# A change to a kernel

A Trainium2 kernel in raw Bass. Each change is traced through the code before it is run; then its result is given, and at the end why.

## The inputs

From the reference program:

~~~python
kernel_name = 'mk_prb_d2_jaxref_r8_6572c2'
~~~

The reference program's inputs, by name, type and shape:

~~~text
L0_attn_u: float32 [2, 1024, 256]
L0_attn_a: float32 [256]
L0_attn_b: float32 [256]
L0_attn_c: float32 [256]
L0_attn_d: float32 [256]
L0_attn_gate_w: float32 [256, 256]
L0_attn_gate_b: float32 [256]
L0_attn_d_lr_u: float32 [256, 4]
L0_attn_d_lr_v: float32 [4, 256]
L0_ffn_W_syn: float32 [1024, 256]
L0_ffn_b_syn: float32 [1024]
L0_ffn_W_out: float32 [256, 1024]
L0_ffn_b_out: float32 [256]
L0_ffn_gamma: float32 [256]
L0_ffn_beta: float32 [256]
L1_attn_Wq: float32 [2048, 256]
L1_attn_Wk: float32 [2048, 256]
L1_attn_Wv: float32 [2048, 256]
L1_attn_Wg: float32 [2048, 256]
L1_attn_Wo: float32 [256, 2048]
L1_attn_Ws1: float32 [16, 256]
L1_attn_Ws2: float32 [1024, 16]
L1_attn_bs2: float32 [1024]
L1_attn_g_norm_weight: float32 [128]
L1_ffn_lut: float32 [16]
L1_ffn_gate_idx: int32 [688, 256]
L1_ffn_up_idx: int32 [688, 256]
L1_ffn_down_idx: int32 [256, 688]
~~~

## The kernel

This version passes the check below. Parts that the changes do not touch are left out, as marked.

~~~python
from contextlib import ExitStack
import numpy as np
import concourse.bass as bass
from concourse import mybir
F32 = mybir.dt.float32
BF16 = mybir.dt.bfloat16
I32 = mybir.dt.int32
ALU = mybir.AluOpType
ACT = mybir.ActivationFunctionType
AX = mybir.AxisListType
P = 128
D = 256
KD = D // P
NB, T = 2, 1024
TILES = NB * T // P
SEQ_TILES = T // P
HEADS, DK, M = 16, 128, 64
GH = 4
GROUPS = HEADS // GH
HD = HEADS * DK
NSYN = 1024
KN = NSYN // P
TOPK = max(1, int(NSYN * (1.0 - 0.9)))
ROUNDS = (TOPK + 7) // 8
INTER = 688
KI = (INTER + P - 1) // P
LAST = INTER - (KI - 1) * P
LUT = 16
LN_EPS = 1e-5
CLAMP = 32.0
QK_SCALE = float(DK) ** -0.5
LOW = -3.0e38
LUT_AT = (0, KD * INTER, 2 * KD * INTER)
LUT_END = LUT_AT[2] + KI * D
ARENA = 12544
MISC = 14
Y_STEPS = 4
N_SOFT = 7
N_TOP = 2 * ROUNDS
LUT_PARTS = ((0, KD * INTER), (KD * INTER, KD * INTER), (2 * KD * INTER, KI * D))
F_PARTS = ((P, 0, 0, 3 * P, 0), (P, 1, 0, 2 * P, 3), (LAST, 1, 2 * P, P, KI - 1))
V_F = 2 * len(F_PARTS)
TOP_HEAD = 17
Z_BANKS = (6, 7)
VZ = GZ = 7
def reached(eng, sem, tile, per_tile, nth):
    value = tile * per_tile + nth
    if isinstance(value, int) and value <= 0:
        return
    eng.wait_ge(sem, value)
def unit(eng, sem, tile, group, nth=1, per_unit=1):
    reached(eng, sem, tile, GROUPS * per_unit, group * per_unit + nth)
def slot(head):
    return 2 * (1 - head % 2) + head // 2
def o_slot(head):
    return 2 * (head % 2) + head // 2
def build(nc, a, out):
    with ExitStack() as ctx:
        def sb(name, shape, dt=F32):
            return ctx.enter_context(nc.sbuf_tensor(name, shape, dt))
        def sem(name):
            return ctx.enter_context(nc.semaphore(name))
        bank = ctx.enter_context(nc.psum_tensor("bank", [P, 8, 512], F32))
# ... lines 64 to 66 left out
        wg = sb("wg", [P, KD, HD])
# ... lines 68 to 81 left out
        ident = sb("ident", [P, P])
# ... lines 83 to 89 left out
        s_qk = sb("s_qk", [P, HEADS * M])
        s_v = sb("s_v", [P, HEADS // 2, DK])
        csum = sb("csum", [P, HEADS * M])
        zbuf = sb("zbuf", [P, 2, NSYN])
        z = zbuf[:, 0, :]
        zw = zbuf[:, 1, :]
# ... lines 96 to 112 left out
        arena = sb("arena", [P, ARENA])
        used = [0]
        def cut(words):
            v = arena[:, used[0]:used[0] + words]
            used[0] += words
            return v
        hT = cut(1024).rearrange("p (k t) -> p k t", k=KN)
# ... lines 120 to 123 left out
        v_sb = cut(1024).rearrange("p (b n) -> p b n", b=2)
        es = cut(512).rearrange("p (b n) -> p b n", b=2)
# ... lines 126 to 135 left out
        sg = cut(1024).rearrange("p (b n) -> p b n", b=2)
# ... lines 137 to 163 left out
        xy_dram = nc.dram_tensor("xy_scratch", (TILES * P, D), F32, kind="Internal").ap()
# ... lines 165 to 205 left out
        z_sb = sem("z_sb")
# ... lines 207 to 209 left out
        z_hc = sem("z_hc")
# ... lines 211 to 216 left out
        reset_qk = sem("reset_qk")
        reset_v = sem("reset_v")
# ... lines 219 to 225 left out
        c_v = sem("c_v")
        p_s = sem("p_s")
        v_sc = sem("v_sc")
        c_es = sem("c_es")
        p_g = sem("p_g")
        c_th = sem("c_th")
        v_sg = sem("v_sg")
# ... lines 233 to 235 left out
        c_cs = sem("c_cs")
# ... lines 237 to 241 left out
        p_ok = sem("p_ok")
        p_su = sem("p_su")
        v_su = sem("v_su")
        v_soft = sem("v_soft")
# ... lines 246 to 251 left out
        c_o = sem("c_o")
# ... lines 253 to 255 left out
        v_og = sem("v_og")
        p_ogT = sem("p_ogT")
        c_ogT = sem("c_ogT")
        p_s2 = sem("p_s2")
        v_s2 = sem("v_s2")
# ... lines 261 to 268 left out
        def apart(eng):
            eng.sem_inc(spare, 1)
        def tiles(eng, step):
            for g in range(GROUPS):
                step(0, g)
            with eng.Fori(1, TILES - 2) as i:
                for g in range(GROUPS):
                    step(i, g)
            for i in (TILES - 2, TILES - 1):
                for g in range(GROUPS):
                    step(i, g)
            step(TILES, 0)
            step(TILES, 1)
        def has_before(i):
            return not isinstance(i, int) or i > 0
        def parts(i, g):
            if not isinstance(i, int):
                return (True,) * 6
            n, end = GROUPS * i + g, GROUPS * TILES
            return 0 <= n < end, n + 1 < end, 0 < n <= end, 1 < n <= end + 1, i + 1 < TILES, i + 2 < TILES
# ... lines 289 to 331 left out
            def load_x(j):
                reached(sp, z_xn, j, 1, 0)
                sp.dma_start(x_in[:], a["u"][bass.ds(j * P, P), :]).then_inc(l_x, 16)
            def load_xy(j):
                reached(sp, z_g, j, GZ, -2)
                sp.dma_start(xy_in[:], xy_dram[bass.ds(j * P, P), :]).then_inc(l_xy, 16)
            def step(i, g):
                now, nxt, prv, prv2, tile1, tile2 = parts(i, g)
                if g == 0 and tile2:
                    load_x(i + 2)
                if g == 1 and has_before(i):
                    reached(sp, v_fin, i, 1, 0)
                    sp.dma_start(out[bass.ds((i - 1) * P, P), :], o_fin[:]).then_inc(st_out, 16)
                if g == 2 and tile2:
                    load_xy(i + 2)
# ... lines 347 to 353 left out
        def _(pe):
            def mm(o, lhsT, rhs, start, stop):
                return pe.matmul(o, lhsT, rhs, start=start, stop=stop)
# ... lines 357 to 369 left out
            for n in range(8):
                e, c = n // 4, n % 4
                pe.wait_ge(c_xn, 8 if n == 0 else 8)
                for k in range(KD):
                    ins = mm(bank[:, n, :], gate_wT[:, k, e * P:(e + 1) * P], xnT_all[:, k, c * 512:(c + 1) * 512], k == 0, k == KD - 1)
# ... lines 375 to 393 left out
            def l0_xnT(j):
                reached(pe, z_xn, j, 1, 1)
                for k in range(KD):
                    ins = pe.transpose(bank[:, 5, k * P:(k + 1) * P], xn[:, k * P:(k + 1) * P], ident[:])
                ins.then_inc(z_t, 1)
            def l0_z(j):
                reached(pe, z_part, j, 5, 5)
                for c in range(2):
                    n = 0
                    for s in range(3):
                        for k in range(KD):
                            ins = mm(bank[:, Z_BANKS[c], :], x_part[:, s, k * P:(k + 1) * P], t_syn[:, k, c * 512:(c + 1) * 512], n == 0, n == 5)
                            n += 1
                    ins.then_inc(z_mm, 1)
            def l0_hT(j):
                reached(pe, z_hid, j, 1, 1)
                for n in range(KN):
                    ins = pe.transpose(bank[:, n // 4, (n % 4) * P:(n % 4 + 1) * P], zw[:, n * P:(n + 1) * P], ident[:])
                ins.then_inc(z_hT, 1)
            def l0_out(j):
                reached(pe, z_hc, j, 1, 1)
                for n in range(KN):
                    ins = mm(bank[:, 3, 0:D], hT[:, n, :], t_out[:, n, :], n == 0, n == KN - 1)
                ins.then_inc(z_out, 1)
            def l0_xT(j):
                reached(pe, z_v, j, VZ, VZ)
                for k in range(KD):
                    ins = pe.transpose(bank[:, 3, k * P:(k + 1) * P], norm[:, k * P:(k + 1) * P], ident[:])
                ins.then_inc(z_x2t, 1)
# ... lines 423 to 425 left out
            for n, (at, w) in enumerate(LUT_PARTS):
                first = 0 if n % 2 == 0 else 3
                pe.wait_ge(v_lut, 9)
                if n == 0:
                    pe.wait_ge(z_sb, 0 + 2)
                if n == 2:
                    pe.wait_ge(c_lut, 3)
# ... lines 433 to 451 left out
            def project(o, w, g):
                for k in range(KD):
                    ins = mm(o, xT[:, k, :], w[:, k, g * 512:(g + 1) * 512], k == 0, k == KD - 1)
                return ins
            def step(i, g):
                now, nxt, prv, prv2, tile1, tile2 = parts(i, g)
                n1, p1, p2 = (g + 1) % GROUPS, (g - 1) % GROUPS, (g - 2) % GROUPS
                if now:
# ... lines 460 to 468 left out
                    mm(bank[:, 3, 0:256], tri[:], es[:, g % 2, :], True, False)
                    mm(bank[:, 3, 0:256], last_row[:], csum[:, g * 256:(g + 1) * 256], False, True).then_inc(p_cs, 1)
                if prv:
                    unit(pe, v_soft, i, g - 1, N_SOFT, N_SOFT)
# ... lines 473 to 496 left out
                    ins.then_inc(p_down, 1)
                if g == 0 and now:
                    ffn(w_gate, 0, p_gate)
                if g == 1 and tile1:
                    l0_hT(i + 1)
                if g == 3 and now:
                    ffn(w_up, 0, p_up)
                    if tile1:
# ... lines 505 to 531 left out
                if nxt:
                    if g == 0:
                        reached(pe, v_f, i, V_F, V_F // 2)
                    if g == 1 and tile1:
                        reached(pe, z_hc, i + 1, 1, 1)
                    if g == 3:
                        reached(pe, v_f, i, V_F, V_F)
                    project(bank[:, 0, :], wq, n1)
                    project(bank[:, 1, :], wk, n1).then_inc(p_qk, 1)
                if now:
                    unit(pe, v_a, i, g)
                    unit(pe, v_su, i, g - GROUPS)
                    for h in range(GH):
                        s = (GH * g + h) * M
                        mm(bank[:, 4, h * M:(h + 1) * M], am[:, h * P:(h + 1) * P], es[:, g % 2, h * M:(h + 1) * M], True, False)
                        ins = mm(bank[:, 4, h * M:(h + 1) * M], qkT[:, h * P:(h + 1) * P], s_qk[:, s:s + M], False, True)
                    ins.then_inc(p_ok, 1)
                    unit(pe, v_w2, i, g - 1)
                    for h in range(GH):
                        ins = mm(bank[:, 5, h * M:(h + 1) * M], qk[:, 512 + h * P:512 + (h + 1) * P], es[:, g % 2, h * M:(h + 1) * M], True, True)
                    ins.then_inc(p_su, 1)
                if prv:
# ... lines 554 to 558 left out
                        unit(pe, c_v, i, g)
                    else:
                        unit(pe, c_v, i, g - 1)
                    if g == 2 and tile2:
                        reached(pe, z_sb, i + 2, 2, 2)
                    for h in range(GH):
                        lo, q, w = (h % 2) * M, h // 2, slot(h) * P
                        o = bank[:, 6 + h % 2, q * P:(q + 1) * P]
                        mm(o, wm[:, w:w + P], v_sb[:, p1 % 2, h * P:(h + 1) * P], True, False)
                        ins = mm(o, pT[lo:lo + M, q * P:(q + 1) * P], s_v[lo:lo + M, 2 * p1 + q, :], False, True)
                    ins.then_inc(p_o, 1)
                    if now:
                        unit(pe, v_su, i, g)
                    for h in range(GH):
                        lo, q = (h % 2) * M, h // 2
                        ins = mm(bank[lo:lo + M, 5, q * P:(q + 1) * P], es[:, p1 % 2, h * M:(h + 1) * M], v_sb[:, p1 % 2, h * P:(h + 1) * P], True, True)
                    ins.then_inc(p_s2, 1)
                if nxt:
                    if g == 3:
                        reached(pe, c_s1, i + 1, 1, 1)
                    elif g == -1:
                        reached(pe, c_s1, i, 1, 1)
                    else:
                        unit(pe, c_esT, i, g)
                    mm(bank[:, 3, 0:256], s16[:], ws2[:, n1 * 256:(n1 + 1) * 256], True, True).then_inc(p_s, 1)
                    if prv:
                        unit(pe, c_o, i, g - 1, 2, 2)
                    if g == -1:
                        reached(pe, z_sb, 1, 2, 2)
                    project(bank[:, 7, :], wv, n1).then_inc(p_v, 1)
                    if now:
                        unit(pe, v_soft, i, g, 1, N_SOFT)
                    project(bank[:, 4, :], wg, n1).then_inc(p_g, 1)
                if g == 0 and tile2:
                    if prv:
                        unit(pe, v_s2, i, g - 1)
                    else:
                        unit(pe, v_su, i, g)
                    l0_xnT(i + 2)
                if g == 1:
                    if tile1:
                        unit(pe, v_sc, i, g + 1)
                        l0_out(i + 1)
                    if tile2:
                        unit(pe, c_o, i, g - 1, 2, 2)
                        unit(pe, c_v, i, g + 1)
                        l0_z(i + 2)
            def ffn(w, first, done):
                for c in range(KI):
                    r = P if c < KI - 1 else LAST
                    for k in range(KD):
                        ins = mm(bank[0:r, first + c // 3, (c % 3) * P:(c % 3 + 1) * P], w[:, k, c * P:c * P + r], xT[:, k, :], k == 0, k == KD - 1)
                ins.then_inc(done, 1)
# ... lines 612 to 614 left out
        def _(act):
            def copy(o, i_, scale=1.0):
                return act.activation(o, i_, ACT.Copy, scale=scale)
            for n in range(8):
                act.wait_ge(t_xn, n + 1)
                if n == 0:
                    act.wait_ge(ld_misc, 16 * MISC)
                copy(xnT_all[:, n // 4, (n % 4) * 512:(n % 4 + 1) * 512], bank[:, n, :]).then_inc(c_xn, 1)
            act.activation(aa, cols[:, 0, :], ACT.Tanh).then_inc(c_aa, 1)
            for n in range(8):
                e = n // 4
# ... lines 626 to 628 left out
            act.wait_ge(t_lr, 1)
            copy(r42, bank[0:4, 0, 0:NB]).then_inc(c_lr, 1)
            def l0_xnT(j):
                reached(act, z_t, j, 1, 1)
                reached(act, z_part, j, 5, 0)
                copy(xnT[:], bank[:, 5, 0:D]).then_inc(z_c, 1)
            def l0_hT(j):
                reached(act, z_hT, j, 1, 1)
                copy(hT, bank[:, 0:2, :]).then_inc(z_hc, 1)
            def l0_xT(j):
                reached(act, z_x2t, j, 1, 1)
                reached(act, p_up, j, 1, 0)
                copy(xT[:], bank[:, 3, 0:D]).then_inc(z_x2, 1)
            l0_xnT(0)
            for n, (at, w) in enumerate(LUT_PARTS):
                act.wait_ge(t_hot, LUT * (n + 1))
                for c in range(3):
                    lo, hi = c * 512, min(w, (c + 1) * 512)
                    copy(w_lut[:, at + lo:at + hi], bank[:, (0 if n % 2 == 0 else 3) + c, 0:hi - lo], 0.5 if n == 2 else 1.0).then_inc(c_lut, 1)
            l0_hT(0)
            l0_xT(0)
            l0_xnT(1)
            def step(i, g):
                now, nxt, prv, prv2, tile1, tile2 = parts(i, g)
                p1 = (g - 1) % GROUPS
                if now:
                    unit(act, p_qkT, i, g)
                    unit(act, p_ok, i, g - 1)
                    copy(qkT[:, 0:512], bank[:, 0, :]).then_inc(c_qkT, 1)
                    copy(qkT[:, 512:1024], bank[:, 1, :]).then_inc(c_qkT, 1)
                    unit(act, p_cs, i, g)
                    copy(csum[:, g * 256:(g + 1) * 256], bank[:, 3, 0:256]).then_inc(c_cs, 1)
                if prv:
                    unit(act, p_pT, i, g - 1)
                    unit(act, p_o, i, g - 2)
                    copy(pT, bank[:, 5, 0:256]).then_inc(c_pT, 1)
                if prv2:
                    unit(act, p_ogT, i, g - 2)
                    unit(act, p_wo, i, g - 3)
                    copy(ogT, bank[:, 6, :]).then_inc(c_ogT, 1)
                if now:
                    unit(act, p_esT, i, g)
                    unit(act, p_w2, i, g - 2)
                    copy(esT[:, g % 2, :], bank[:, 3, 0:256]).then_inc(c_esT, 1)
                if g == 0 and now:
                    reached(act, p_gate, i, 1, 1)
                    reached(act, p_down, i, 1, 0)
                    for r, b, lo, w, k0 in F_PARTS:
                        act.activation(f_th[0:r, k0:k0 + w // P, :].rearrange("p k t -> p (k t)"), bank[0:r, b, lo:lo + w],
                                       ACT.Tanh, scale=0.5).then_inc(c_fth, 1)
                if g == 1 and tile1:
                    l0_hT(i + 1)
                if g == 3 and tile1:
                    l0_xT(i + 1)
                if (g == 3 and tile1) or g == -1:
                    reached(act, p_s1, i + 1 if g == 3 else i, 1, 1)
                    unit(act, p_s, i, g)
                    copy(s16[0:16, :], bank[0:16, 3, 0:P]).then_inc(c_s1, 1)
                if now:
                    unit(act, v_soft, i, g, 3, N_SOFT)
                    act.activation(ox, ox, ACT.Exp).then_inc(c_soft, 1)
                if prv:
                    unit(act, p_o, i, g - 1)
                    unit(act, v_oss, i, g - 2)
                    unit(act, p_ogT, i, g - 2)
                    act.activation(osq, bank[:, 6:8, 0:256], ACT.Square).then_inc(c_o, 1)
                    copy(o_sb, bank[:, 6:8, 0:256]).then_inc(c_o, 1)
                if nxt:
                    unit(act, v_sc, i, g + 1)
                    act.activation(es[:, (g + 1) % 2, :], es[:, (g + 1) % 2, :], ACT.Exp).then_inc(c_es, 1)
                    unit(act, p_v, i, g + 1)
                    unit(act, p_s2, i, g - 1)
                    copy(v_sb[:, (g + 1) % 2, :], bank[:, 7, :]).then_inc(c_v, 1)
                    unit(act, p_g, i, g + 1)
                    unit(act, v_og, i, g - 1)
                    act.activation(sg[:, (g + 1) % 2, :], bank[:, 4, :], ACT.Tanh, scale=0.5).then_inc(c_th, 1)
                if g == 0 and tile2:
                    l0_xnT(i + 2)
            step(0, -1)
            tiles(act, step)
        @block.vector
        def _(dve):
# ... lines 711 to 714 left out
            dve.wait_ge(ld_misc, 16 * MISC)
            dve.tensor_copy(ident_b[:], ident[:]).then_inc(v_const, 1)
            n = 0
            for t in range(TILES):
# ... lines 719 to 724 left out
            for t in range(TILES):
                ts(xn_all[:, t, :], x_all[:, t, :], mean1[:, t, 0:1], rstd1[:, t:t + 1], ALU.subtract, ALU.mult).then_inc(v_xn, 1)
            dve.wait_ge(ld_syn, 32)
            out_flat = t_out[:, :, :].rearrange("p k n -> p (k n)")
            syn_flat = zbuf[:, :, :].rearrange("p a n -> p (a n)")
            dve.tensor_reduce(scales[:, 0:1], syn_flat, AX.X, ALU.add, apply_absolute_value=True).then_inc(v_tern, 1)
            dve.tensor_reduce(scales[:, 1:2], out_flat, AX.X, ALU.add, apply_absolute_value=True).then_inc(v_tern, 1)
            dve.wait_ge(t_tern, 1)
            ts(scales[:, 2:4], bank[:, 0, 0:2], 1.0 / (NSYN * D), None, ALU.mult).then_inc(v_tern, 1)
            dve.wait_ge(v_tern, 3)
            ts(scales[:, 4:6], scales[:, 2:4], 1e-8, 0.5, ALU.add, ALU.mult).then_inc(v_tern, 1)
# ... lines 736 to 782 left out
            def l0_xn(j):
                reached(dve, l_x, j, 16, 16)
                reached(dve, z_t, j, 1, 0)
                reached(dve, z_xnb, j, 1, 0)
                ts(xn[:], x_in[:], mean1[:, bass.ds(j, 1), 0:1].rearrange("p a b -> p (a b)"), rstd1[:, bass.ds(j, 1)], ALU.subtract, ALU.mult).then_inc(z_xn, 1)
            def l0_zsb(j):
                reached(dve, z_hid, j, 1, 0)
                for c in range(2):
                    reached(dve, z_mm, j, 2, c + 1)
                    stt(z[:, c * 512:(c + 1) * 512], bank[:, Z_BANKS[c], :], scales[:, 2:3], b_syn[:, c * 512:(c + 1) * 512], ALU.mult, ALU.add).then_inc(z_sb, 1)
            def l0_top(j, steps):
                for n in steps:
                    r, strike = n // 2, n % 2
                    if n == 0:
                        reached(dve, z_sb, j, 2, 2)
                    else:
                        reached(dve, z_top, j, N_TOP, n)
                    src = z if r == 0 else zw
                    if strike:
                        if n == 1:
                            reached(dve, z_hT, j, 1, 0)
                        apart(dve)
                        dve.match_replace(out=zw, in_to_replace=top8[:, r % 2, :], in_values=src, imm_value=LOW).then_inc(z_top, 1)
                    else:
                        apart(dve)
                        dve.max(out=top8[:, r % 2, :], in_=src).then_inc(z_top, 1)
            def l0_hidden(j):
                reached(dve, z_top, j, N_TOP, N_TOP - 1)
                k = TOPK - 8 * (ROUNDS - 1) - 1
                ts(thr[:], top8[:, (ROUNDS - 1) % 2, k:k + 1], 0.0, None, ALU.max).then_inc(z_top, 1)
                reached(dve, z_top, j, N_TOP, N_TOP)
                stt(zw, z, thr[:, 0:1], z, ALU.is_ge, ALU.mult).then_inc(z_hid, 1)
            def l0_norm(j, part):
                par = j % 2
                if part == 0:
                    reached(dve, z_out, j, 1, 1)
                    reached(dve, z_xnb, j, 1, 1)
                    reached(dve, z_x2t, j, 1, 0)
                    stt(norm[:], bank[:, 3, 0:D], scales[:, 3:4], xn_b[:], ALU.mult, ALU.add).then_inc(z_v, 1)
                    reached(dve, z_v, j, VZ, 1)
                    dve.bn_stats(stat[:, 0, :], norm[:]).then_inc(z_v, 1)
                    reached(dve, z_v, j, VZ, 2)
                    apart(dve)
                    dve.bn_aggr(mv[:, 0, :], stat[:, 0, :]).then_inc(z_v, 1)
                elif part == 1:
                    reached(dve, z_g, j, GZ, 2)
                    ts(norm[:], norm[:], mv[:, 0, 0:1], rs[:, 0, 1:2], ALU.subtract, ALU.mult).then_inc(z_v, 1)
                elif part == 2:
                    reached(dve, z_g, j, GZ, 5)
                    x = x1[:, bass.ds(par, 1), :].rearrange("p a d -> p (a d)")
                    apart(dve)
                    dve.bn_stats(stat[:, 1, :], x).then_inc(z_v, 1)
                    reached(dve, z_v, j, VZ, 5)
                    apart(dve)
                    dve.bn_aggr(mv[:, 1, :], stat[:, 1, :]).then_inc(z_v, 1)
                else:
                    reached(dve, z_g, j, GZ, 7)
                    x = x1[:, bass.ds(par, 1), :].rearrange("p a d -> p (a d)")
                    ts(norm[:], x, mv[:, 1, 0:1], rs[:, 1, 1:2], ALU.subtract, ALU.mult).then_inc(z_v, 1)
# ... lines 842 to 871 left out
            def renew(i, states, done):
                def zero():
                    for x in states:
                        dve.memset(x, 0.0).then_inc(done, 1)
                if isinstance(i, int):
                    if i % SEQ_TILES == 0:
                        zero()
                    else:
                        dve.sem_inc(done, len(states))
                else:
                    apart(dve)
                    with dve.If(i == SEQ_TILES):
                        zero()
                    with dve.Else():
                        dve.sem_inc(done, len(states))
            def rope(i, g):
                unit(dve, p_qk, i, g)
                unit(dve, g_rope, i, g, 0, 2)
                v = bank[:, 0:2, :].rearrange("p b (h a m) -> p (b h) a m", a=2, m=64)
                cos = rope_now[:, None, None, 0:64].to_broadcast([P, 2 * GH, 2, 64])
                sin = rope_now[:, None, None, 64:128].to_broadcast([P, 2 * GH, 2, 64])
                tt(t1.rearrange("p (h a m) -> p h a m", a=2, m=64), v, cos, ALU.mult).then_inc(v_rope, 1)
                tt(t2.rearrange("p (h a m) -> p h a m", a=2, m=64), v[:, :, ::-1, :], sin, ALU.mult).then_inc(v_rope, 1)
            def heads(x, n):
                return x.rearrange("p (h m) -> p h m", h=GH)
            def over(x, n):
                return x[:, :, None].to_broadcast([P, GH, n])
            def step(i, g):
                now, nxt, prv, prv2, tile1, tile2 = parts(i, g)
                p1 = (g - 1) % GROUPS
                j, top = None, []
                if g in (2, 3) and tile2:
                    half = TOP_HEAD // 2
                    j, top = i + 2, list(range(0, half) if g == 2 else range(half, TOP_HEAD))
                if g == 0 and tile1:
                    j, top = i + 1, list(range(TOP_HEAD, N_TOP - 1))
                def some(n):
                    l0_top(j, top[:n])
                    del top[:n]
                if g == 0 and now:
                    reached(dve, p_ok, i, GROUPS, 0)
                    reached(dve, c_cs, i, GROUPS, 0)
                    renew(i, [s_qk[:], csum[:]], reset_qk)
                if g == 0 and tile2:
                    l0_xn(i + 2)
                if now:
                    unit(dve, c_cs, i, g)
                    unit(dve, v_soft, i, g - 1, N_SOFT, N_SOFT)
                    dve.reciprocal(enz, csum[:, g * 256:(g + 1) * 256]).then_inc(v_enz, 1)
                if g == 1 and tile1:
                    l0_hidden(i + 1)
                if g == 0 and now:
                    for n, (r, b, lo, w, k0) in enumerate(F_PARTS):
                        reached(dve, c_fth, i, 3, 3)
                        f = f_th[0:r, k0:k0 + w // P, :].rearrange("p k t -> p (k t)")
                        stt(f, f, 1.0, bank[0:r, b, lo:lo + w], ALU.add, ALU.mult).then_inc(v_f, 1)
                if g == 3 and now:
                    for n, (r, b, lo, w, k0) in enumerate(F_PARTS):
                        reached(dve, p_up, i, 1, 1)
                        reached(dve, v_f, i, V_F, 3)
                        f = f_th[0:r, k0:k0 + w // P, :].rearrange("p k t -> p (k t)")
                        tt(f, f, bank[0:r, b, lo:lo + w], ALU.mult).then_inc(v_f, 1)
                if now:
                    unit(dve, p_a, i, g)
                    unit(dve, p_ok, i, g - 1)
                    tt(heads(am, P), heads(bank[:, 4, :], P), tri[:, None, :].to_broadcast([P, GH, P]), ALU.mult).then_inc(v_a, 1)
                if prv:
                    unit(dve, p_w2, i, g - 1)
                    unit(dve, p_o, i, g - 2)
                    tt(wm.rearrange("p (b q t) -> p b q t", b=2, q=2), bank[:, 5:7, 0:256].rearrange("p b (q t) -> p b q t", q=2),
                       tri[:, None, None, :].to_broadcast([P, 2, 2, P]), ALU.mult).then_inc(v_w2, 1)
                if g == 2 and tile1:
                    l0_norm(i + 1, 1)
                if g == 1 and has_before(i):
                    reached(dve, p_wo, i, GROUPS, 0)
                    reached(dve, st_out, i - 1, 16, 0)
                    x = x1[:, bass.ds((i + 1) % 2, 1), :].rearrange("p a d -> p (a d)")
                    tt(o_fin[:], x, bank[:, 2, 0:D], ALU.add).then_inc(v_fin, 1)
                if nxt:
                    if g in (3, -1):
                        reached(dve, rope_ld, i + 1 if g == 3 else i, 1, 1)
                    rope(i, g + 1)
                some(2)
                if now:
                    unit(dve, p_su, i, g)
                    s = s_qk[:, g * 256:(g + 1) * 256]
                    tt(s, s, bank[:, 5, 0:256], ALU.add).then_inc(v_su, 1)
                    unit(dve, p_ok, i, g)
                    unit(dve, v_enz, i, g)
                    stt(ox, bank[:, 4, 0:256], QK_SCALE, enz, ALU.mult, ALU.mult).then_inc(v_soft, 1)
                    unit(dve, v_soft, i, g, 1, N_SOFT)
                    dve.tensor_reduce(small[:, 0, :], heads(ox, M), AX.X, ALU.max).then_inc(v_soft, 1)
                    unit(dve, v_soft, i, g, 2, N_SOFT)
                    tt(heads(ox, M), heads(ox, M), over(small[:, 0, :], M), ALU.subtract).then_inc(v_soft, 1)
                if g == 2 and tile1:
                    l0_norm(i + 1, 2)
                some(2)
                if prv:
                    unit(dve, p_s2, i, g - 1)
                    s = s_v[:, 2 * p1:2 * p1 + 2, :]
                    tt(s, s, bank[:, 5, 0:256].rearrange("p (q n) -> p q n", q=2), ALU.add).then_inc(v_s2, 1)
                if g == 0 and now:
                    reached(dve, v_s2, i, GROUPS, 0)
                    renew(i, [s_v[:]], reset_v)
                if nxt:
                    unit(dve, p_s, i, g + 1)
                    unit(dve, c_es, i, g)
                    unit(dve, p_s2, i, g - 1)
                    ts(es[:, (g + 1) % 2, :], bank[:, 3, 0:256], -CLAMP, CLAMP, ALU.max, ALU.min).then_inc(v_sc, 1)
                if prv:
                    unit(dve, c_o, i, g - 1, 1, 2)
                    dve.tensor_reduce(small[:, 4, :], heads(osq, DK), AX.X, ALU.add).then_inc(v_oss, 1)
                if now:
                    unit(dve, c_soft, i, g)
                    dve.tensor_reduce(small[:, 1, :], heads(ox, M), AX.X, ALU.add).then_inc(v_soft, 1)
                    unit(dve, v_soft, i, g, 4, N_SOFT)
                    dve.reciprocal(small[:, 2, :], small[:, 1, :]).then_inc(v_soft, 1)
                    tt(ox, ox, enz, ALU.mult).then_inc(v_soft, 1)
                    unit(dve, v_soft, i, g, 6, N_SOFT)
                    unit(dve, p_pT, i, g - 1)
                    tt(heads(pr, M), heads(ox, M), over(small[:, 2, :], M), ALU.mult).then_inc(v_soft, 1)
                if g == 2 and tile1:
                    l0_norm(i + 1, 3)
                some(2)
                if prv:
                    unit(dve, g_r, i, g - 1, 2, 2)
                    unit(dve, v_sg, i, g - 1)
# ... lines 999 to 1003 left out
                        ins.then_inc(v_og4, 1)
                    unit(dve, v_og4, i, g - 1, 4, 4)
                    dve.sem_inc(v_og, 1)
                if nxt:
                    unit(dve, c_th, i, g + 1)
                    r = sg[:, (g + 1) % 2, :]
                    stt(r, r, 1.0, bank[:, 4, :], ALU.add, ALU.mult).then_inc(v_sg, 1)
                some(len(top))
                if g == 1 and tile1:
                    l0_norm(i + 1, 0)
                if g == 1 and tile2:
                    l0_zsb(i + 2)
            step(0, -1)
            tiles(dve, step)
        @block.gpsimd
        def _(pool):
            tt, ts = pool.tensor_tensor, pool.tensor_scalar
            pool.wait_ge(v_stat, 2 * TILES)
            pool.wait_ge(v_const, 1)
            ts(rstd1[:], mean1[:, :, 1], LN_EPS, None, ALU.add).then_inc(g_rstd, 1)
            pool.wait_ge(g_rstd, 1)
            tt(rstd1[:], rstd1[:], half_neg[:], ALU.pow).then_inc(g_rstd, 1)
            def l0_parts(j):
                reached(pool, z_c, j, 1, 1)
                reached(pool, z_mm, j, 2, 0)
                for n in range(5):
                    if n > 0:
                        reached(pool, z_part, j, 5, n)
                    apart(pool)
                    if n % 2 == 0:
                        ins = pool.tensor_copy(x_part[:, n // 2, :], xnT[:])
                    else:
                        ins = tt(xnT[:], xnT[:], x_part[:, n // 2, :], ALU.subtract)
                    ins.then_inc(z_part, 1)
            def l0_xnb(j):
                reached(pool, z_xn, j, 1, 1)
                reached(pool, z_v, j, VZ, 1 - VZ)
                tt(xn_b[:], xn[:], rows[:, 0, :], ALU.add).then_inc(z_xnb, 1)
            def l0_norm(j, part):
                par = j % 2
                n = 0 if part == 0 else 5
                if part != 1:
                    reached(pool, z_v, j, VZ, 3 if part == 0 else 6)
                    q = 0 if part == 0 else 1
                    apart(pool)
                    ts(rs[:, q, 0:1], mv[:, q, 1:2], LN_EPS, None, ALU.add).then_inc(z_g, 1)
                    reached(pool, z_g, j, GZ, n + 1)
                    tt(rs[:, q, 1:2], rs[:, q, 0:1], half_neg[:, 0:1], ALU.pow).then_inc(z_g, 1)
                else:
                    reached(pool, z_v, j, VZ, 4)
                    tt(norm[:], norm[:], rows[:, 1, :], ALU.mult).then_inc(z_g, 1)
                    reached(pool, z_g, j, GZ, 3)
                    tt(norm[:], norm[:], rows[:, 2, :], ALU.add).then_inc(z_g, 1)
                    reached(pool, z_g, j, GZ, 4)
                    reached(pool, l_xy, j, 16, 16)
                    reached(pool, v_fin, j, 1, -1)
                    x = x1[:, bass.ds(par, 1), :].rearrange("p a d -> p (a d)")
                    tt(x, norm[:], xy_in[:], ALU.add).then_inc(z_g, 1)
            pool.wait_ge(ld_misc, 16 * MISC)
            l0_parts(0)
# ... lines 1064 to 1068 left out
            def rope_rows(t):
                pool.tensor_copy(rope_now[:], rope_tab[:, bass.ds(t % SEQ_TILES, 1), :].rearrange("p a n -> p (a n)")).then_inc(rope_ld, 1)
            def half(x, q):
                return x.rearrange("p (h a m) -> p h a m", a=2, m=64)[:, :, q, :]
            def step(i, g):
                now, nxt, prv, prv2, tile1, tile2 = parts(i, g)
                if g == -1:
                    rope_rows(0)
                if g == 3 and tile1:
                    unit(pool, v_rope, i, g, 2, 2)
                    apart(pool)
                    rope_rows(i + 1)
                if g == 1 and tile2:
                    l0_parts(i + 2)
                if g == 2 and tile1:
                    l0_norm(i + 1, 1)
                if nxt:
                    unit(pool, v_rope, i, g + 1, 2, 2)
                    unit(pool, p_su, i, g)
                    tt(half(qk, 0), half(t1, 0), half(t2, 0), ALU.subtract).then_inc(g_rope, 1)
                    tt(half(qk, 1), half(t1, 1), half(t2, 1), ALU.add).then_inc(g_rope, 1)
                if g == 2 and tile1:
                    l0_norm(i + 1, 2)
                if g == 2 and tile2:
                    l0_xnb(i + 2)
                if prv:
                    unit(pool, v_oss, i, g - 1)
                    unit(pool, v_og, i, g - 2)
                    apart(pool)
                    ts(small[:, 3, :], small[:, 4, :], 1.0 / DK, LN_EPS, ALU.mult, ALU.add).then_inc(g_r, 1)
                    unit(pool, g_r, i, g - 1, 1, 2)
                    tt(small[:, 5, :], small[:, 3, :], half_neg[:, 0:GH], ALU.pow).then_inc(g_r, 1)
                if g == 1 and tile1:
                    l0_norm(i + 1, 0)
            step(0, -1)
            tiles(pool, step)
_OUT = (TILES * P, D)
def kernel(**inputs):
# ... lines 1107 to 1110 left out
    def arr(name):
        return _np.asarray(inputs[name])
    def col(name):
        return arr(name).reshape(KD, P).T
# ... lines 1115 to 1152 left out
    aps = {n: nc.dram_tensor("in_" + n, x.shape, _mybir.dt.from_np(x.dtype), kind="ExternalInput").ap() for n, x in arrays.items()}
    res = nc.dram_tensor("result", _OUT, F32, kind="ExternalOutput").ap()
# ... lines 1155 to 1158 left out
~~~

## The check

Each version is built for the chip and then run in the instruction-level simulator with its race detector on. The run must end, and the outputs must be finite and agree with the reference within bounds. A version can fail by a data race, a semaphore race, a deadlock, NaN or inf, wrong values, a read of memory that it has not written, or a refusal by the build. The simulator fills memory that was never written with NaN and refuses most reads of bytes that still belong to an earlier tile.

## Change 1, to the kernel above

~~~diff
--- before.py
+++ after.py
@@ -40,8 +40,9 @@
 LUT_PARTS = ((0, KD * INTER), (KD * INTER, KD * INTER), (2 * KD * INTER, KI * D))
 F_PARTS = ((P, 0, 0, 3 * P, 0), (P, 1, 0, 2 * P, 3), (LAST, 1, 2 * P, P, KI - 1))
 V_F = 2 * len(F_PARTS)
-TOP_HEAD = 17
-Z_BANKS = (6, 7)
+TOP_OF = {2: (0, 6), 3: (6, 13), 0: (13, 21), 1: (21, N_TOP - 1)}
+TOP_HEAD = TOP_OF[3][1]
+Z_BANKS = (7, 6)
 VZ = GZ = 7
 def reached(eng, sem, tile, per_tile, nth):
     value = tile * per_tile + nth
@@ -399,6 +400,8 @@
             def l0_z(j):
                 reached(pe, z_part, j, 5, 5)
                 for c in range(2):
+                    if c == 1:
+                        reached(pe, z_hc, j, 1, 0)
                     n = 0
                     for s in range(3):
                         for k in range(KD):
@@ -408,7 +411,7 @@
             def l0_hT(j):
                 reached(pe, z_hid, j, 1, 1)
                 for n in range(KN):
-                    ins = pe.transpose(bank[:, n // 4, (n % 4) * P:(n % 4 + 1) * P], zw[:, n * P:(n + 1) * P], ident[:])
+                    ins = pe.transpose(bank[:, 5 + n // 4, (n % 4) * P:(n % 4 + 1) * P], zw[:, n * P:(n + 1) * P], ident[:])
                 ins.then_inc(z_hT, 1)
             def l0_out(j):
                 reached(pe, z_hc, j, 1, 1)
@@ -497,8 +500,6 @@
                     ins.then_inc(p_down, 1)
                 if g == 0 and now:
                     ffn(w_gate, 0, p_gate)
-                if g == 1 and tile1:
-                    l0_hT(i + 1)
                 if g == 3 and now:
                     ffn(w_up, 0, p_up)
                     if tile1:
@@ -532,8 +533,6 @@
                 if nxt:
                     if g == 0:
                         reached(pe, v_f, i, V_F, V_F // 2)
-                    if g == 1 and tile1:
-                        reached(pe, z_hc, i + 1, 1, 1)
                     if g == 3:
                         reached(pe, v_f, i, V_F, V_F)
                     project(bank[:, 0, :], wq, n1)
@@ -559,20 +558,12 @@
                         unit(pe, c_v, i, g)
                     else:
                         unit(pe, c_v, i, g - 1)
-                    if g == 2 and tile2:
-                        reached(pe, z_sb, i + 2, 2, 2)
                     for h in range(GH):
                         lo, q, w = (h % 2) * M, h // 2, slot(h) * P
                         o = bank[:, 6 + h % 2, q * P:(q + 1) * P]
                         mm(o, wm[:, w:w + P], v_sb[:, p1 % 2, h * P:(h + 1) * P], True, False)
                         ins = mm(o, pT[lo:lo + M, q * P:(q + 1) * P], s_v[lo:lo + M, 2 * p1 + q, :], False, True)
                     ins.then_inc(p_o, 1)
-                    if now:
-                        unit(pe, v_su, i, g)
-                    for h in range(GH):
-                        lo, q = (h % 2) * M, h // 2
-                        ins = mm(bank[lo:lo + M, 5, q * P:(q + 1) * P], es[:, p1 % 2, h * M:(h + 1) * M], v_sb[:, p1 % 2, h * P:(h + 1) * P], True, True)
-                    ins.then_inc(p_s2, 1)
                 if nxt:
                     if g == 3:
                         reached(pe, c_s1, i + 1, 1, 1)
@@ -581,14 +572,22 @@
                     else:
                         unit(pe, c_esT, i, g)
                     mm(bank[:, 3, 0:256], s16[:], ws2[:, n1 * 256:(n1 + 1) * 256], True, True).then_inc(p_s, 1)
+                if prv:
+                    if now:
+                        unit(pe, v_su, i, g)
+                    for h in range(GH):
+                        lo, q = (h % 2) * M, h // 2
+                        ins = mm(bank[lo:lo + M, 5, q * P:(q + 1) * P], es[:, p1 % 2, h * M:(h + 1) * M], v_sb[:, p1 % 2, h * P:(h + 1) * P], True, True)
+                    ins.then_inc(p_s2, 1)
+                if nxt:
+                    if now:
+                        unit(pe, v_soft, i, g, 1, N_SOFT)
+                    project(bank[:, 4, :], wg, n1).then_inc(p_g, 1)
                     if prv:
                         unit(pe, c_o, i, g - 1, 2, 2)
                     if g == -1:
                         reached(pe, z_sb, 1, 2, 2)
                     project(bank[:, 7, :], wv, n1).then_inc(p_v, 1)
-                    if now:
-                        unit(pe, v_soft, i, g, 1, N_SOFT)
-                    project(bank[:, 4, :], wg, n1).then_inc(p_g, 1)
                 if g == 0 and tile2:
                     if prv:
                         unit(pe, v_s2, i, g - 1)
@@ -597,12 +596,15 @@
                     l0_xnT(i + 2)
                 if g == 1:
                     if tile1:
+                        unit(pe, c_o, i, g - 1, 2, 2)
+                        unit(pe, v_s2, i, g - 1)
+                        l0_hT(i + 1)
+                    if tile2:
+                        unit(pe, c_v, i, g + 1)
+                        l0_z(i + 2)
+                    if tile1:
                         unit(pe, v_sc, i, g + 1)
                         l0_out(i + 1)
-                    if tile2:
-                        unit(pe, c_o, i, g - 1, 2, 2)
-                        unit(pe, c_v, i, g + 1)
-                        l0_z(i + 2)
             def ffn(w, first, done):
                 for c in range(KI):
                     r = P if c < KI - 1 else LAST
@@ -634,7 +636,7 @@
                 copy(xnT[:], bank[:, 5, 0:D]).then_inc(z_c, 1)
             def l0_hT(j):
                 reached(act, z_hT, j, 1, 1)
-                copy(hT, bank[:, 0:2, :]).then_inc(z_hc, 1)
+                copy(hT, bank[:, 5:7, :]).then_inc(z_hc, 1)
             def l0_xT(j):
                 reached(act, z_x2t, j, 1, 1)
                 reached(act, p_up, j, 1, 0)
@@ -676,8 +678,6 @@
                     for r, b, lo, w, k0 in F_PARTS:
                         act.activation(f_th[0:r, k0:k0 + w // P, :].rearrange("p k t -> p (k t)"), bank[0:r, b, lo:lo + w],
                                        ACT.Tanh, scale=0.5).then_inc(c_fth, 1)
-                if g == 1 and tile1:
-                    l0_hT(i + 1)
                 if g == 3 and tile1:
                     l0_xT(i + 1)
                 if (g == 3 and tile1) or g == -1:
@@ -696,12 +696,14 @@
                 if nxt:
                     unit(act, v_sc, i, g + 1)
                     act.activation(es[:, (g + 1) % 2, :], es[:, (g + 1) % 2, :], ACT.Exp).then_inc(c_es, 1)
+                    unit(act, p_g, i, g + 1)
+                    unit(act, v_og, i, g - 1)
+                    act.activation(sg[:, (g + 1) % 2, :], bank[:, 4, :], ACT.Tanh, scale=0.5).then_inc(c_th, 1)
                     unit(act, p_v, i, g + 1)
                     unit(act, p_s2, i, g - 1)
                     copy(v_sb[:, (g + 1) % 2, :], bank[:, 7, :]).then_inc(c_v, 1)
-                    unit(act, p_g, i, g + 1)
-                    unit(act, v_og, i, g - 1)
-                    act.activation(sg[:, (g + 1) % 2, :], bank[:, 4, :], ACT.Tanh, scale=0.5).then_inc(c_th, 1)
+                if g == 1 and tile1:
+                    l0_hT(i + 1)
                 if g == 0 and tile2:
                     l0_xnT(i + 2)
             step(0, -1)
@@ -900,26 +902,21 @@
                 now, nxt, prv, prv2, tile1, tile2 = parts(i, g)
                 p1 = (g - 1) % GROUPS
                 j, top = None, []
-                if g in (2, 3) and tile2:
-                    half = TOP_HEAD // 2
-                    j, top = i + 2, list(range(0, half) if g == 2 else range(half, TOP_HEAD))
-                if g == 0 and tile1:
-                    j, top = i + 1, list(range(TOP_HEAD, N_TOP - 1))
+                if (g in (2, 3) and tile2) or (g in (0, 1) and tile1):
+                    j, top = i + (2 if g in (2, 3) else 1), list(range(*TOP_OF[g]))
                 def some(n):
                     l0_top(j, top[:n])
                     del top[:n]
-                if g == 0 and now:
-                    reached(dve, p_ok, i, GROUPS, 0)
-                    reached(dve, c_cs, i, GROUPS, 0)
-                    renew(i, [s_qk[:], csum[:]], reset_qk)
+                if g == -1:
+                    renew(0, [s_qk[:], csum[:]], reset_qk)
+                if g == 2 and tile2:
+                    l0_zsb(i + 2)
                 if g == 0 and tile2:
                     l0_xn(i + 2)
                 if now:
                     unit(dve, c_cs, i, g)
                     unit(dve, v_soft, i, g - 1, N_SOFT, N_SOFT)
                     dve.reciprocal(enz, csum[:, g * 256:(g + 1) * 256]).then_inc(v_enz, 1)
-                if g == 1 and tile1:
-                    l0_hidden(i + 1)
                 if g == 0 and now:
                     for n, (r, b, lo, w, k0) in enumerate(F_PARTS):
                         reached(dve, c_fth, i, 3, 3)
@@ -935,23 +932,25 @@
                     unit(dve, p_a, i, g)
                     unit(dve, p_ok, i, g - 1)
                     tt(heads(am, P), heads(bank[:, 4, :], P), tri[:, None, :].to_broadcast([P, GH, P]), ALU.mult).then_inc(v_a, 1)
+                if g == 3 and tile1:
+                    l0_norm(i + 1, 3)
                 if prv:
                     unit(dve, p_w2, i, g - 1)
                     unit(dve, p_o, i, g - 2)
                     tt(wm.rearrange("p (b q t) -> p b q t", b=2, q=2), bank[:, 5:7, 0:256].rearrange("p b (q t) -> p b q t", q=2),
                        tri[:, None, None, :].to_broadcast([P, 2, 2, P]), ALU.mult).then_inc(v_w2, 1)
                 if g == 2 and tile1:
-                    l0_norm(i + 1, 1)
+                    l0_norm(i + 1, 0)
                 if g == 1 and has_before(i):
                     reached(dve, p_wo, i, GROUPS, 0)
                     reached(dve, st_out, i - 1, 16, 0)
                     x = x1[:, bass.ds((i + 1) % 2, 1), :].rearrange("p a d -> p (a d)")
                     tt(o_fin[:], x, bank[:, 2, 0:D], ALU.add).then_inc(v_fin, 1)
+                some(2)
                 if nxt:
                     if g in (3, -1):
                         reached(dve, rope_ld, i + 1 if g == 3 else i, 1, 1)
                     rope(i, g + 1)
-                some(2)
                 if now:
                     unit(dve, p_su, i, g)
                     s = s_qk[:, g * 256:(g + 1) * 256]
@@ -964,20 +963,19 @@
                     unit(dve, v_soft, i, g, 2, N_SOFT)
                     tt(heads(ox, M), heads(ox, M), over(small[:, 0, :], M), ALU.subtract).then_inc(v_soft, 1)
                 if g == 2 and tile1:
-                    l0_norm(i + 1, 2)
-                some(2)
+                    l0_norm(i + 1, 1)
+                if nxt:
+                    unit(dve, p_s, i, g + 1)
+                    unit(dve, c_es, i, g)
+                    unit(dve, p_s2, i, g - 2)
+                    ts(es[:, (g + 1) % 2, :], bank[:, 3, 0:256], -CLAMP, CLAMP, ALU.max, ALU.min).then_inc(v_sc, 1)
                 if prv:
                     unit(dve, p_s2, i, g - 1)
                     s = s_v[:, 2 * p1:2 * p1 + 2, :]
                     tt(s, s, bank[:, 5, 0:256].rearrange("p (q n) -> p q n", q=2), ALU.add).then_inc(v_s2, 1)
-                if g == 0 and now:
-                    reached(dve, v_s2, i, GROUPS, 0)
-                    renew(i, [s_v[:]], reset_v)
-                if nxt:
-                    unit(dve, p_s, i, g + 1)
-                    unit(dve, c_es, i, g)
-                    unit(dve, p_s2, i, g - 1)
-                    ts(es[:, (g + 1) % 2, :], bank[:, 3, 0:256], -CLAMP, CLAMP, ALU.max, ALU.min).then_inc(v_sc, 1)
+                if g == 1 and tile1:
+                    some(2)
+                    l0_hidden(i + 1)
                 if prv:
                     unit(dve, c_o, i, g - 1, 1, 2)
                     dve.tensor_reduce(small[:, 4, :], heads(osq, DK), AX.X, ALU.add).then_inc(v_oss, 1)
@@ -990,9 +988,11 @@
                     unit(dve, v_soft, i, g, 6, N_SOFT)
                     unit(dve, p_pT, i, g - 1)
                     tt(heads(pr, M), heads(ox, M), over(small[:, 2, :], M), ALU.mult).then_inc(v_soft, 1)
-                if g == 2 and tile1:
-                    l0_norm(i + 1, 3)
-                some(2)
+                some(1)
+                if nxt:
+                    unit(dve, c_th, i, g + 1)
+                    r = sg[:, (g + 1) % 2, :]
+                    stt(r, r, 1.0, bank[:, 4, :], ALU.add, ALU.mult).then_inc(v_sg, 1)
                 if prv:
                     unit(dve, g_r, i, g - 1, 2, 2)
                     unit(dve, v_sg, i, g - 1)
@@ -1004,15 +1004,16 @@
                         ins.then_inc(v_og4, 1)
                     unit(dve, v_og4, i, g - 1, 4, 4)
                     dve.sem_inc(v_og, 1)
-                if nxt:
-                    unit(dve, c_th, i, g + 1)
-                    r = sg[:, (g + 1) % 2, :]
-                    stt(r, r, 1.0, bank[:, 4, :], ALU.add, ALU.mult).then_inc(v_sg, 1)
+                if g == 0 and now:
+                    reached(dve, v_s2, i, GROUPS, 0)
+                    renew(i, [s_v[:]], reset_v)
+                if g == 3 and tile1:
+                    reached(dve, p_ok, i, GROUPS, GROUPS)
+                    reached(dve, c_cs, i, GROUPS, GROUPS)
+                    renew(i + 1, [s_qk[:], csum[:]], reset_qk)
+                if g == 2 and tile1:
+                    l0_norm(i + 1, 2)
                 some(len(top))
-                if g == 1 and tile1:
-                    l0_norm(i + 1, 0)
-                if g == 1 and tile2:
-                    l0_zsb(i + 2)
             step(0, -1)
             tiles(dve, step)
         @block.gpsimd
@@ -1081,16 +1082,14 @@
                 if g == 1 and tile2:
                     l0_parts(i + 2)
                 if g == 2 and tile1:
-                    l0_norm(i + 1, 1)
+                    l0_norm(i + 1, 0)
                 if nxt:
                     unit(pool, v_rope, i, g + 1, 2, 2)
                     unit(pool, p_su, i, g)
                     tt(half(qk, 0), half(t1, 0), half(t2, 0), ALU.subtract).then_inc(g_rope, 1)
                     tt(half(qk, 1), half(t1, 1), half(t2, 1), ALU.add).then_inc(g_rope, 1)
                 if g == 2 and tile1:
-                    l0_norm(i + 1, 2)
-                if g == 2 and tile2:
-                    l0_xnb(i + 2)
+                    l0_norm(i + 1, 1)
                 if prv:
                     unit(pool, v_oss, i, g - 1)
                     unit(pool, v_og, i, g - 2)
@@ -1098,8 +1097,10 @@
                     ts(small[:, 3, :], small[:, 4, :], 1.0 / DK, LN_EPS, ALU.mult, ALU.add).then_inc(g_r, 1)
                     unit(pool, g_r, i, g - 1, 1, 2)
                     tt(small[:, 5, :], small[:, 3, :], half_neg[:, 0:GH], ALU.pow).then_inc(g_r, 1)
-                if g == 1 and tile1:
-                    l0_norm(i + 1, 0)
+                if g == 2 and tile1:
+                    l0_norm(i + 1, 2)
+                if g == 2 and tile2:
+                    l0_xnb(i + 2)
             step(0, -1)
             tiles(pool, step)
 _OUT = (TILES * P, D)
~~~

### Trace

1. The diff in order.
- Constants: `TOP_OF` splits the top-k steps over g=2,3,0,1; `Z_BANKS` becomes (7, 6).
- PE `l0_z`: adds a z_hc wait before the second bank.
- PE/ACT `l0_hT`: moves from banks 0:2 to 5:7, and to the end of step g=1.
- PE step: two waits for l0_hT/z_sb go. The p_s2 matmuls (bank 5, reading es and v_sb) move behind the p_s matmul. wg (bank 4) goes before wv (bank 7). The g=1 tail becomes hT, z, out.
- ACT: the sg Tanh goes before the v_sb copy.
- DVE: the s_qk/csum reset moves to steps -1 and 3, l0_zsb to g=2, l0_hidden later in g=1. The l0_norm parts shift. The es clamp moves before the s_v add, and its wait goes from p_s2 (g-1) to p_s2 (g-2). The v_sg and v_og work swaps, and the s_v reset moves.
- Pool: l0_norm parts and l0_xnb shift.

2. Counts of the top-k. TOPK = int(1024*(1.0 - 0.9)) = 102 (1.0 - 0.9 is slightly below a tenth; 102.4 truncates either way), ROUNDS = 13, N_TOP = 26. `TOP_OF` covers 0..5, 6..12, 13..20 and 21..24, 25 steps altogether. l0_hidden waits for nth 25, adds the 26th, and waits for 26. At g=1 four steps remain: `some(2)` before rope and `some(2)` before `l0_hidden(i + 1)`. All four are issued, so this closes.

3. Does the swapped wg/wv order hang? PE at step g issues p_s, waits v_su(g), issues p_s2, waits v_soft(g,1), issues p_g, then waits c_o(g-1) and issues p_v. ACT squares bank 6:8 on p_o(g-1), exponentiates es on v_sc(g+1), then waits p_g(g+1), then p_v(g+1). DVE publishes v_su and the first v_soft before it waits p_s(g+1). Each wait points to something issued earlier by its partner. At step (0,-1) p_g needs nothing printed here, and p_v needs z_sb 4, from the start-up lines (left out in part). No cycle is visible.

4. Bank 5/6 under the new l0_hT. At (0,1) PE waits c_o value 2*(0+0)+2 = 2, so ACT has read banks 6 and 7 for group 0, and v_s2 value 1, so DVE has read bank 5. The wm read of bank 5:7 precedes that v_s2 in DVE's stream, and p_o(0) itself could not have been issued without v_w2 if the partly omitted waits hold. ACT's copy of 5:7 increments z_hc. The second bank of `l0_z(2)`, bank 6, waits `reached(pe, z_hc, 2, 1, 0)`, value 2: l0_hT(0) and l0_hT(1). That closes bank 6. Bank 7 waits c_v for group 2, which ACT issues before its `l0_hT(1)`, so PE and ACT do not block each other.

5. The es buffers: who reads the slot that the clamp overwrites? DVE in step g writes `es[:, (g + 1) % 2, :]`. PE in step g, prv branch, reads `es[:, p1 % 2, ...]` with p1 = (g-1)%4. Parity of g-1 equals parity of g+1, so it is the same 256-word slot. At step (0,1): p1 = 0, PE reads es slot 0 (group 0); DVE writes es slot 0 (group 2).

6. Semaphore values at (0,1). PE increments p_s2 first at step (0,1), since prv is false at g=0 (n=0). The old wait, `unit(dve, p_s2, i, g - 1)`, asked for 0*4+0+1 = 1, precisely these matmuls. The new wait, `unit(dve, p_s2, i, g - 2)`, asks for 0*4-1+1 = 0, so `reached` returns without a wait. At a middle step (3,2) the new value is 12+0+1 = 13, while the reading matmuls of that step raise p_s2 to 12+1+1 = 14. At the last writing step (15,2) it is 61 against 62. It is always one short.

7. Does another wait cover it? The clamp also waits `unit(dve, p_s, i, g + 1)`. Before the change the p_s matmul came after the p_s2 matmuls on PE; now it comes before them, so its completion says nothing about them. `c_es(i, g)` is ACT's exponent of group g's es, earlier still. Does v_su order them? PE waits `unit(pe, v_su, i, g)` before the p_s2 matmuls, but DVE issues v_su earlier in the same step, so that orders an early DVE add before the PE read, not the read before the clamp. PE's v_soft wait comes after those matmuls and is likewise met early.

8. What follows the clamp on DVE is `unit(dve, p_s2, i, g - 1)`, the right value but behind the write. ACT then waits only v_sc(g+1) before its Exp in place on that slot, and its p_s2 (g-1) wait stands later, before the v_sb copy. So both the clamp and the Exp are unordered with four matmuls reading es. In time, too: PE raises p_s and immediately starts the p_s2 matmuls, while DVE is released by that same p_s. The overlap is direct.

9. v_sb in the same reorder: the copy into `v_sb[:, (g + 1) % 2, :]` keeps its wait on p_s2 (g-1). Closed. Bank 5 for p_s2: it waits v_su(g), so the p_su contents have been read. Closed.

10. The reset at g=3: DVE waits p_ok and c_cs at 4(i+1), so PE's reads of s_qk and ACT's csum writes are finished. DVE's own reciprocal read is at the head of the same step, and DVE waits for its v_enz increment before the reset. The `If` takes i+1 == 8 as its condition with i a loop value, and the integer steps give 15 at i=14; `tile1` stops i=15. Closed.

11. l0_norm part 3 at g=3 now stands after DVE's p_a wait. Whether PE's l0_xT comes before p_a is in omitted lines (partly left out: PE, step), so a hang there cannot be settled. It would lie at (0,3), after (0,1). Pool parts 0, 1, 2 follow DVE's parts 0, 1, 2 at g=2 without a visible cycle: part 1 on DVE needs z_g 2 and Pool has issued it before rope.

12. Weighing: the es overwrite exists from step (0,1), on every schedule, with the reader and writer on different engines and no semaphore between. It precedes any possible trouble at (0,3). Wrong values could follow from the same overlap, but a race detector would meet the unordered pair first. The forecast is a data race on es between PE's p_s2 matmuls and DVE's clamp (then ACT's Exp).

Verdict before the run: it fails with a data race (chance of passing: 4 in 100).

### Result

The version failed with a data race.

~~~text
RaceCondition: Single-core race (core 0)
WRITE(arena) without proper synchronization with prior op READ(arena) which is PE instruction #673, but this WRITE is only synchronized with PE instructions through #672.
Prior Instruction I-1001 :  PE Matmult wait:S[v_su]>=2 out=[dt.float32@bank_set+2560:[[4096, 64], [1, 128]]] in=[dt.float32@arena_set+5120:[[12544, 128], [1, 128]], dt.float32@arena_set+6144:[[12544, 128], [1, 64]]] start_tensor_calc=True stop_tensor_calc=True tile_size=(128, 64) tile_position=(0, 0) 
Current Instruction I-3709 : DVE TensorScalarPtr wait:S[c_es]>=2 out=[dt.float32@arena_set+6144:[[12544, 128], [1, 256]]] in=[dt.float32@bank_set+1536:[[4096, 128], [1, 256]], -32, 32] op0=AluOpType.max reverse0=False op1=AluOpType.min reverse1=False apply_transpose=False is_tensor_scalar_addr=False is_scalar_tensor_tensor=False is_tensor_tensor_scan=False negate_second_output=False  update:S[v_sc]++1
~~~

## Trying a fix

Steps 5 to 8 found it: I-1001 is the first p_s2 matmul of (0,1), I-3709 the clamp, both at arena 6144. The clamp's p_s2 count must regain g - 1. Two moved DVE blocks also break order: v_sg stands before v_og, l0_norm part 0 behind c_cs.

~~~diff
--- before.py
+++ after.py
@@ -912,4 +912,6 @@
                 if g == 2 and tile2:
                     l0_zsb(i + 2)
+                if g == 2 and tile1:
+                    l0_norm(i + 1, 0)
                 if g == 0 and tile2:
                     l0_xn(i + 2)
@@ -929,10 +931,10 @@
                         f = f_th[0:r, k0:k0 + w // P, :].rearrange("p k t -> p (k t)")
                         tt(f, f, bank[0:r, b, lo:lo + w], ALU.mult).then_inc(v_f, 1)
+                if g == 3 and tile1:
+                    l0_norm(i + 1, 3)
                 if now:
                     unit(dve, p_a, i, g)
                     unit(dve, p_ok, i, g - 1)
                     tt(heads(am, P), heads(bank[:, 4, :], P), tri[:, None, :].to_broadcast([P, GH, P]), ALU.mult).then_inc(v_a, 1)
-                if g == 3 and tile1:
-                    l0_norm(i + 1, 3)
                 if prv:
                     unit(dve, p_w2, i, g - 1)
@@ -940,6 +942,4 @@
                     tt(wm.rearrange("p (b q t) -> p b q t", b=2, q=2), bank[:, 5:7, 0:256].rearrange("p b (q t) -> p b q t", q=2),
                        tri[:, None, None, :].to_broadcast([P, 2, 2, P]), ALU.mult).then_inc(v_w2, 1)
-                if g == 2 and tile1:
-                    l0_norm(i + 1, 0)
                 if g == 1 and has_before(i):
                     reached(dve, p_wo, i, GROUPS, 0)
@@ -968,5 +968,5 @@
                     unit(dve, p_s, i, g + 1)
                     unit(dve, c_es, i, g)
-                    unit(dve, p_s2, i, g - 2)
+                    unit(dve, p_s2, i, g - 1)
                     ts(es[:, (g + 1) % 2, :], bank[:, 3, 0:256], -CLAMP, CLAMP, ALU.max, ALU.min).then_inc(v_sc, 1)
                 if prv:
@@ -990,8 +990,4 @@
                     tt(heads(pr, M), heads(ox, M), over(small[:, 2, :], M), ALU.mult).then_inc(v_soft, 1)
                 some(1)
-                if nxt:
-                    unit(dve, c_th, i, g + 1)
-                    r = sg[:, (g + 1) % 2, :]
-                    stt(r, r, 1.0, bank[:, 4, :], ALU.add, ALU.mult).then_inc(v_sg, 1)
                 if prv:
                     unit(dve, g_r, i, g - 1, 2, 2)
@@ -1005,4 +1001,8 @@
                     unit(dve, v_og4, i, g - 1, 4, 4)
                     dve.sem_inc(v_og, 1)
+                if nxt:
+                    unit(dve, c_th, i, g + 1)
+                    r = sg[:, (g + 1) % 2, :]
+                    stt(r, r, 1.0, bank[:, 4, :], ALU.add, ALU.mult).then_inc(v_sg, 1)
                 if g == 0 and now:
                     reached(dve, v_s2, i, GROUPS, 0)
~~~

The clamp now follows all four readers. At (0,1) ACT's Tanh needs v_og 1, which DVE would raise only after c_th 3: v_og goes first again. Part 0 reads bank 3, which the p_cs matmuls behind c_cs overwrite: it moves ahead of that wait. Part 3 moves before p_a, against step 11's possible cycle. The remaining risk is PE's left-out lines: bank 3 and bank 6 likely rely on a z_v or z_sb wait there. Chance of passing: 72 in 100.

The patched version passed the check.

The run confirms the patch as a whole; it was not run on a chip, and no run tested one hunk alone. The g - 1 wait cures the race. The clamp stays ahead of the s_v add, but the v_sg and v_og swap is given up. Part 0 of `l0_norm` still moves to g=2, now ahead of the c_cs wait. Moving part 3 before p_a guards against a cycle guessed from left-out lines, so its need is unproven.

## Why change 1 failed

A slot may be refilled only after its last reader, so where reader and writer are on different engines some wait ahead of the write must count that reader's own increment or one that is ordered after it. In the original kernel the clamp's g - 1 wait did so, and PE also issued the p_s matmul after the p_s2 matmuls. p_s2 sits on the last of the four matmuls, and the Trainium skill on TensorE says matmuls complete in program order.

A chip is exposed too: the skill's architecture overview says engines run in parallel, ordered only by semaphores, so a matmul could read group 2's values.

The trace in hindsight. The forecast was right. Step 6 decided it, with step 7 showing that p_s, c_es and v_su do not cover the read. Step 3 is false where it says that each wait points to something issued earlier and that no cycle is visible: it passes over ACT's `unit(act, v_og, i, g - 1)` before the sg Tanh, while the change put DVE's wait for that Tanh ahead of v_og. The race was reported instead of this hang, and the patched version raises v_og first again.

Step 11 sees no visible cycle in the `l0_norm` parts, but overlooks that DVE's part 0 then stood behind `unit(dve, c_cs, i, g)`. At g=2 that count needs PE's csum matmuls, which write the words of bank 3 that part 0 still has to read. By the printed lines this gives overwritten data, or a hang if a left-out wait holds PE back. Neither of these two faults was shown by a run alone.

The unordered Exp of step 8 follows from code alone and is cured by the same wait, through v_sc. Steps 4 and 11 leaned on left-out lines, and step 10 closed the reset without the waits on reset_qk, which are not printed. The possible hang at (0,3) stays unsettled, since the patched version moves part 3 ahead of the p_a wait.

To carry over. When an engine's matmuls are reordered or a double-buffer wait is loosened, compute the wait's value against the increment of the last reader of that slot; where it falls short, check whether another wait ahead of the write still rests on something ordered after that reader. For each block that moved, also check that no wait now ahead of it depends on what the block itself signals, or lets its input be overwritten.
